# Windowed attention with MLP, then banded convolution with per-pixel generated kernels

A Trainium2 kernel in raw Bass, and a series of changes to it. Each change is traced through the code, then its result is given.

`mix_tokens` runs windowed attention and an MLP over 8-row tiles and writes a padded scratch image, which `convolve` processes in 16-row bands. In `convolve` each engine runs its own `step` under `pipelined`, with four bands in flight: `l` (pointwise), `m` (depthwise taps and coefficients), `n` (products) and `o` (the tail of the sums). For each of the 36 values of `q`, the tensor engine builds a kernel in `ps_k[q % 2]` and the vector engine multiplies it with `enh` into one of 12 `products` buffers. Vector or gpsimd merges add some pairs, and `add_term` accumulates the terms into `ps_t[j % 2]` by transposes. The scalar engine then copies each chunk out through `sum_out` and `chunk_out`; the order between engines comes from counting semaphores and from each engine's own program order.

## The inputs

The reference program's inputs, by name, type and shape:

~~~text
x: float32 [8, 128, 128, 128]
L0_conv_Wq: float32 [128, 128]
L0_conv_bq: float32 [128]
L0_conv_Wk: float32 [128, 128]
L0_conv_bk: float32 [128]
L0_conv_Wv: float32 [128, 128]
L0_conv_bv: float32 [128]
L0_conv_W1: float32 [256, 128]
L0_conv_b1: float32 [256]
L0_conv_W2: float32 [128, 256]
L0_conv_b2: float32 [128]
L1_conv_w_conv1_pw: float32 [128, 128, 1, 1]
L1_conv_b_conv1_pw: float32 [128]
L1_conv_w_conv1_dw: float32 [128, 1, 3, 3]
L1_conv_b_conv1_dw: float32 [128]
L1_conv_w_conv2_g: float32 [16, 8, 3, 3]
L1_conv_b_conv2_g: float32 [16]
L1_conv_w_conv2_pw: float32 [16, 8, 1, 1]
L1_conv_b_conv2_pw: float32 [16]
L1_conv_w_conv211: float32 [16, 128, 1, 1]
L1_conv_b_conv211: float32 [16]
L1_conv_attgamma: float32 [1, 16, 1, 1]
L1_conv_ga1: float32 [1, 128, 1, 1]
L1_conv_selfb: float32 [1, 16, 128]
L1_conv_selfw: float32 [1, 16, 2304]
~~~

## The kernel

This version passes the check below. Parts that the changes do not touch are left out, as marked.

~~~python
from contextlib import ExitStack
import concourse.bass as bass
from concourse import mybir
FP32 = mybir.dt.float32
FP32R = mybir.dt.float32r
ALU = mybir.AluOpType
ACT = mybir.ActivationFunctionType
AXIS_X = mybir.AxisListType.X
C = 128
H = W = 128
GS = 8
WIN = GS * GS
HID = 256
BANK = 512
TILES_PER_IMAGE = H // GS
PAIRS = W // GS // 2
HALF = W // 2
ROWS = 16
BANDS_PER_IMAGE = H // ROWS
PAD = 2
WP = W + 2
XROWS = ROWS + 4
EROWS = ROWS + 2
CHUNK_ROWS = BANK // W
CHUNKS = ROWS // CHUNK_ROWS
PW_CHUNKS = XROWS // CHUNK_ROWS
TAPS = 9
NSET = 16
Q = CHUNKS * TAPS
PRODUCTS = 12
TAP_BUFFERS = 4
HALVES = ((0, 10), (10, 18))
VECTOR_MERGES = tuple(TAPS * j + t for j in range(CHUNKS) for t in (0, 2)) + (4, 22)
POOL_MERGES = tuple(TAPS * j + 6 for j in range(CHUNKS))
OPS = [op for q in range(Q) for op in [("product", q)] + [("merge", q - 2)] * (q - 2 in VECTOR_MERGES)]
OP_COUNT = {op: i + 1 for i, op in enumerate(OPS)}
PARTNERS = {q + 1 for q in VECTOR_MERGES + POOL_MERGES}
TERMS = [q for q in range(Q) if q not in PARTNERS]
VECTOR_TERMS = [q for q in TERMS if q not in POOL_MERGES]
TERM_SLOT = {q: q + (7 if q in POOL_MERGES else 3 if q in VECTOR_MERGES else 1) for q in TERMS}
FIRST_TERM = [min((TERM_SLOT[q], q) for q in TERMS if q // TAPS == j)[1] for j in range(CHUNKS)]
LAST_TERM = [max((TERM_SLOT[q], q) for q in TERMS if q // TAPS == j)[1] for j in range(CHUNKS)]
TERM_COUNT = {q: i + 1 for i, q in enumerate(sorted(VECTOR_TERMS, key=lambda q: (TERM_SLOT[q], q)))}
BACK_SLOTS = [TERM_SLOT[LAST_TERM[j]] + 2 for j in range(CHUNKS)]
ATT_HIGH, ATT_LOW = 23.2, 25
CONV_SLOTS = 18
COEFFICIENT_SLOT = 21
PW_SLOTS = [25, 27, 29, 31, 33]
def at_least(engine, semaphore, value):
    if isinstance(value, int) and value <= 0:
        return
    engine.wait_ge(semaphore, value)
def pipelined(engine, steps, parts, step):
    def peeled(s):
        step([s - k if 0 <= s - k < steps else None for k in range(parts)], s % 2)
    for s in range(4):
        peeled(s)
    with engine.Fori(2, steps // 2) as i:
        for s in range(2):
            step([i * 2 + (s - k) for k in range(parts)], s)
    for s in range(steps, steps + parts - 1):
        peeled(s)
def window_pair(image_rows, pair):
    return image_rows[:, :, 2 * GS * pair:2 * GS * (pair + 1)].rearrange("c h (w v) -> c w h v", w=2)
def score_window(slot, half):
    group, odd = divmod(slot, 2)
    return 4 * group + ((3, 1) if odd else (0, 2))[half]
def windows(in_window_order):
    return in_window_order.rearrange("c w (h v) -> c w h v", v=GS)
def mix_tokens(nc, x, x2, Wq, bq, Wk, bk, Wv, bv, W1, b1, W2, b2):
    images = x.shape[0]
    tiles = images * TILES_PER_IMAGE
    scale = 1.0 / float(C) ** 0.5
    with ExitStack() as ctx:
        def sb(name, shape, dt=FP32):
            return ctx.enter_context(nc.sbuf_tensor(name, shape, dt))
        def bank(name, banks=1):
            return ctx.enter_context(nc.psum_tensor(name, [C, banks * BANK], FP32))
        def sem(name):
            return ctx.enter_context(nc.semaphore(name))
        raw = sb("raw", [C, 7, C])
        wT = sb("wT", [C, 7, C])
        ident = sb("ident", [C, C])
        bias_q, bias_k, bias_v, bias_2 = (sb(f"bias_{n}", [C, 1]) for n in "qkv2")
        bias_1 = sb("bias_1", [C, 2])
        zero_rows = sb("zero_rows", [C, images, PAD * W])
        xt = [sb(f"xt{p}", [C, GS, W]) for p in range(2)]
        xw = sb("xw", [C, 2 * PAIRS, WIN])
        q_sb = sb("q_sb", [C, 2 * PAIRS, WIN])
        k_sb = sb("k_sb", [C, 2 * PAIRS, WIN])
        vT = [sb(f"vT{p}", [C, PAIRS, C]) for p in range(2)]
        row_max = sb("row_max", [C, PAIRS])
        row_sum = sb("row_sum", [C, PAIRS])
        row_inv = sb("row_inv", [C, PAIRS])
        scores = sb("scores", [C, PAIRS, WIN])
        expd = sb("expd", [C, PAIRS, WIN])
        probs = sb("probs", [C, PAIRS, WIN])
        probsT = sb("probsT", [C, PAIRS, C])
        x1 = sb("x1", [C, GS, W])
        hidden = sb("hidden", [C, 2, 2, BANK])
        xo = [sb(f"xo{p}", [C, GS, W]) for p in range(2)]
        ring = [bank(f"ring{p}") for p in range(2)]
        ps_s = bank("ps_s")
        ps_ta = bank("ps_ta", 2)
        ps_w2 = bank("ps_w2", 2)
        loaded = sem("loaded")
        ident_zero, ident_ready = sem("ident_zero"), sem("ident_ready")
        zeros_ready, zeros_stored = sem("zeros_ready"), sem("zeros_stored")
        wt_done, wt_ready = sem("wt_done"), sem("wt_ready")
        xw_ready = sem("xw_ready")
        x_in = [sem(f"x_in{p}") for p in range(2)]
        stored = [sem(f"stored{p}") for p in range(2)]
        qkv_done, qkv_ready = sem("qkv_done"), sem("qkv_ready")
        s_done, maxed, centred, exp_done = sem("s_done"), sem("maxed"), sem("centred"), sem("exp_done")
# ... lines 115 to 117 left out
        def input_count(m, p):
            return (m - p) // 2 * 16 + 16 if isinstance(m, int) else (m - p) * 8 + 16
        def half(t, h):
            return t[:, :, HALF * h:HALF * (h + 1)]
        def x_tile(n):
            first = (n % TILES_PER_IMAGE) * GS
            return x[bass.ds(n // TILES_PER_IMAGE, 1), :, bass.ds(first, GS), :].rearrange("b c h w -> (b c) h w")
        def x2_tile(n):
            first = (n % TILES_PER_IMAGE) * GS + PAD
            return x2[bass.ds(n // TILES_PER_IMAGE, 1), :, bass.ds(first, GS), :].rearrange("b c h w -> (b c) h w")
        with nc.Block() as block:
            @block.sync
            def _(sp):
                for i, w in enumerate((Wq, Wk, Wv, W1[0:C, :], W1[C:HID, :], W2[:, 0:C], W2[:, C:HID])):
                    sp.dma_start(raw[:, i, :], w).then_inc(loaded, 16)
                for t, b in ((bias_q, bq), (bias_k, bk), (bias_v, bv), (bias_2, b2)):
# ... lines 134 to 141 left out
                def load_and_store(n, p, uses, more=True):
                    if more:
                        sp.wait_ge(x1_ready, 2 * n + 2)
                        sp.dma_start(xt[p][:, :, :], x_tile(n + 2)).then_inc(x_in[p], 16)
                    sp.wait_ge(xo_ready, 2 * n + 2)
                    sp.dma_start(x2_tile(n), xo[p][:, :, :]).then_inc(stored[p], 16)
# ... lines 148 to 164 left out
            def _(pe):
# ... lines 166 to 173 left out
                def project(m, p, which):
                    if which == 0:
                        at_least(pe, x_in[p], input_count(m, p))
                    for h in range(2):
                        if which == 0 and isinstance(m, int) and m == 1:
                            pe.wait_ge(qkv_ready, 5 + h)
                        elif which == 0:
                            at_least(pe, gelu_ready, 4 * m - 5 + h)
                        else:
                            pe.wait_ge(qkv_ready, 6 * m + 1 + h)
                        nc.tensor.matmul(ring[h][:, :], wT[:, which, :], half(xt[p], h), start=True, stop=True).then_inc(qkv_done, 1)
# ... lines 185 to 219 left out
                def mlp_up(n, front):
                    pe.wait_ge(x1_ready, 2 * n + 2)
                    for h in range(2):
                        for m in range(2):
                            if h == 1:
                                pe.wait_ge(gelu_ready, 4 * n + 1 + m)
                            elif front:
                                pe.wait_ge(qkv_ready, 6 * n + 11 + m)
                            else:
                                pe.wait_ge(gelu_ready, 4 * n - 1 + m)
                            nc.tensor.matmul(ring[m][:, :], wT[:, 3 + m, :], x1[:, 4 * h:4 * h + 4, :],
# ... lines 231 to 239 left out
                def step(items, p):
                    m, n = items
                    if m is not None:
                        project(m, p, 0)
                        project(m, p, 1)
                    if n is not None:
                        transpose_probs(n)
                    if m is not None:
                        values(m, p)
                    if n is not None:
                        attend(n, 1 - p)
                    if m is not None:
                        window_scores(m)
                    if n is not None:
                        mlp_up(n, m is not None)
                        mlp_down(n)
                pipelined(pe, tiles, 2, step)
            @block.scalar
            def _(act):
                act.wait_ge(loaded, 16 * 13)
                act.wait_ge(zeros_ready, 2)
                def step(items, p):
                    m, n = items
                    if m is not None:
                        at_least(act, s_done, m)
                        for i, (dst, bias) in enumerate(((q_sb, bias_q), (k_sb, bias_k))):
                            for h in range(2):
                                act.wait_ge(qkv_done, 6 * m + 2 * i + h + 1)
                                nc.scalar.activation(windows(dst[:, PAIRS * h:PAIRS * (h + 1), :]),
                                                     ring[h][:, :].rearrange("c (h w v) -> c w h v", h=GS, v=GS),
                                                     ACT.Identity, bias=bias[:, 0:1]).then_inc(qkv_ready, 1)
                    if n is not None:
                        act.wait_ge(t_done, n + 1)
                        at_least(act, av_done, 2 * n)
                        low = ps_ta[WIN:C, 0:BANK].rearrange("l (g b k) -> l g b k", b=2, k=WIN)
                        nc.scalar.activation(probsT[0:WIN, :, 0:WIN], ps_ta[0:WIN, 0:BANK].rearrange("l (j k) -> l j k", k=WIN), ACT.Copy)
                        for b in range(2):
                            a = nc.scalar.activation(probsT[WIN:C, b:PAIRS:2, WIN:C], low[:, :, 1 - b, :], ACT.Copy)
                        a.then_inc(probsT_ready, 1)
                    if m is not None:
                        for h in range(2):
                            act.wait_ge(qkv_done, 6 * m + 5 + h)
                            nc.scalar.activation(vT[p][:, 4 * h:4 * h + 4, :], ring[h][:, :].rearrange("c (h w) -> c h w", h=4),
                                                 ACT.Copy).then_inc(qkv_ready, 1)
                    if n is not None:
                        at_least(act, w2_done, 2 * n)
                        for h in range(2):
                            for i in range(2):
                                act.wait_ge(w1_done, 4 * n + 2 * h + i + 1)
                                nc.scalar.activation(hidden[:, h, i, :], ring[i][:, :], ACT.Gelu,
                                                     bias=bias_1[:, i:i + 1]).then_inc(gelu_ready, 1)
                    if m is not None:
                        act.wait_ge(centred, m + 1)
                        at_least(act, probs_ready, m)
                        nc.scalar.activation(expd[:, :, :], scores[:, :, :], ACT.Exp, scale=scale).then_inc(exp_done, 1)
                pipelined(act, tiles, 2, step)
            @block.vector
            def _(dve):
# ... lines 298 to 300 left out
                def stores_done(n, p):
                    if isinstance(n, int):
                        at_least(dve, stored[p], (n - p) // 2 * 16)
                    else:
                        dve.wait_ge(stored[p], (n - p) * 8)
                def step(items, p):
                    m, n = items
                    if m is not None:
                        dve.wait_ge(x_in[p], input_count(m, p))
                        at_least(dve, qkv_done, 6 * m)
                        nc.vector.tensor_copy(windows(xw[:, :, :]), xt[p][:, :, :].rearrange("c h (w v) -> c w h v", v=GS)).then_inc(xw_ready, 1)
                    if n is not None:
                        at_least(dve, w1_done, 4 * n)
                        at_least(dve, xo_ready, 2 * n)
                        for h in range(2):
                            dve.wait_ge(av_done, 2 * n + h + 1)
                            nc.vector.scalar_tensor_tensor(
                                out=half(x1, h), in0=ps_ta[:, BANK * h:BANK * (h + 1)].rearrange("c (h w) -> c h w", h=GS),
                                scalar=bias_v[:, 0:1], in1=half(xt[1 - p], h), op0=ALU.add, op1=ALU.add).then_inc(x1_ready, 1)
                    if m is not None:
                        s = ps_s[:, :].rearrange("k (j l) -> k j l", l=WIN)
                        dve.wait_ge(s_done, m + 1)
                        nc.vector.reduce_max(row_max[:, :], s, AXIS_X).then_inc(maxed, 1)
                        dve.wait_ge(maxed, m + 1)
                        at_least(dve, exp_done, m)
                        nc.vector.tensor_tensor(scores[:, :, :], s, row_max[:, :].unsqueeze(2).to_broadcast([C, PAIRS, WIN]),
                                                ALU.subtract).then_inc(centred, 1)
                    if n is not None:
                        stores_done(n, 1 - p)
                        for h in range(2):
                            dve.wait_ge(w2_done, 2 * n + h + 1)
                            nc.vector.scalar_tensor_tensor(
                                out=xo[1 - p][:, 4 * h:4 * h + 4, :], in0=ps_w2[:, BANK * h:BANK * (h + 1)].rearrange("c (h w) -> c h w", w=W),
                                scalar=bias_2[:, 0:1], in1=x1[:, 4 * h:4 * h + 4, :], op0=ALU.add, op1=ALU.add).then_inc(xo_ready, 1)
                    if m is not None:
                        dve.wait_ge(exp_done, m + 1)
                        nc.vector.reduce_sum(row_sum[:, :], expd[:, :, :], AXIS_X).then_inc(summed, 1)
                        dve.wait_ge(summed, m + 1)
                        nc.vector.reciprocal(row_inv[:, :], row_sum[:, :]).then_inc(inverted, 1)
                        dve.wait_ge(inverted, m + 1)
                        at_least(dve, t_done, m)
                        nc.vector.tensor_tensor(probs[:, :, :], expd[:, :, :], row_inv[:, :].unsqueeze(2).to_broadcast([C, PAIRS, WIN]),
                                                ALU.mult).then_inc(probs_ready, 1)
                pipelined(dve, tiles, 2, step)
def convolve(nc, x2, out, w_pw, b_pw, w_dw, b_dw, w_g, b_g, w_att, b_att, w_211, b_211, gamma, ga1, selfb, selfw):
    images = out.shape[0]
    bands = images * BANDS_PER_IMAGE
    SLOTS = 2 * TAPS + 1
    with ExitStack() as ctx:
        ctx.enter_context(nc.allow_non_contiguous_dma(reason="small transposed weights"))
        def sb(name, shape, dt=FP32):
            return ctx.enter_context(nc.sbuf_tensor(name, shape, dt))
        def bank(name, banks=1):
            return ctx.enter_context(nc.psum_tensor(name, [C, banks * BANK], FP32))
        def sem(name):
            return ctx.enter_context(nc.semaphore(name))
# ... lines 357 to 404 left out
        pool_merged, pool_term_done = sem("pool_merged"), sem("pool_term_done")
        sum_done, sumT_ready, back_done, out_ready = sem("sum_done"), sem("sumT_ready"), sem("back_done"), sem("out_ready")
        stored = [sem(f"chunk_stored{j}") for j in range(CHUNKS)]
        LOADS = 7 + CHUNKS * 5 + CHUNKS + 4 * 2
# ... lines 409 to 411 left out
        def rounds(n, p, each):
            return (n - p) // 2 * each if isinstance(n, int) else (n - p) * (each // 2)
        def x_band(n):
            return x2[bass.ds(n // BANDS_PER_IMAGE, 1), :, bass.ds((n % BANDS_PER_IMAGE) * ROWS, XROWS), :].rearrange("b c h w -> (b c) h w")
        def out_chunk(n, j):
            first = (n % BANDS_PER_IMAGE) * ROWS + CHUNK_ROWS * j
            return out[bass.ds(n // BANDS_PER_IMAGE, 1), :, bass.ds(first, CHUNK_ROWS), :].rearrange("b c h w -> (b c) h w")
        with nc.Block() as block:
            @block.sync
            def _(sp):
                sp.wait_ge(zeroed, 1)
                count = [0]
                def load(dst, src):
                    sp.dma_start(dst, src).then_inc(loaded, 16)
                    count[0] += 1
                def column(v):
                    return v.rearrange("(c a) -> c a", a=1)
# ... lines 429 to 448 left out
                def swap_channels(m, p, h):
                    sp.wait_ge(enh_ready, 2 * m + h + 1)
                    lo, hi = HALVES[h]
                    for i in range(2):
                        sp.dma_start(enh[p][i:C:2, 1, lo:hi, :], enh[p][1 - i:C:2, 0, lo:hi, :]).then_inc(swapped[p][h], 16)
                def loads(m, p):
                    at_least(sp, enh_x_ready, m - 1)
                    sp.dma_start(xin[p][:, :, 1:W + 1], x_band(m)).then_inc(x_in[p], 16)
# ... lines 457 to 464 left out
                def store(n, j):
                    sp.wait_ge(out_ready, CHUNKS * n + j + 1)
                    sp.dma_start(out_chunk(n, j), out_sb[:, CHUNK_ROWS * j:CHUNK_ROWS * (j + 1), :]).then_inc(stored[j], 16)
                def step(items, p):
                    l, m, n, o = items
                    b = 1 - p
                    if n is not None:
                        swap_channels(n, p, 1)
                    if o is not None:
                        store(o, CHUNKS - 1)
                    if l is not None:
                        loads(l, p)
                    if n is not None:
                        store(n, 0)
                    if m is not None:
                        swap_channels(m, b, 0)
                        attention_rows(m, b)
                    if n is not None:
                        store(n, 1)
                        store(n, 2)
# ... lines 485 to 488 left out
            def _(pool):
# ... lines 490 to 522 left out
                def add_input(n, p):
                    pool.wait_ge(dw_done, 2 * (TAPS - 1) * (n + 1))
                    at_least(pool, sum_done, CHUNKS * n)
                    nc.gpsimd.tensor_tensor(enh_x[:, :, :], enh[p][:, 0, 1:ROWS + 1, 1:W + 1],
                                            xin[p][:, 2:ROWS + 2, 1:W + 1], ALU.add).then_inc(enh_x_ready, 1)
                def merge(n, index):
                    q = POOL_MERGES[index]
                    pool.wait_ge(product_ready, len(OPS) * n + OP_COUNT["product", q + 1])
                    lead = products[:, q % PRODUCTS, :, :]
                    nc.gpsimd.tensor_tensor(lead, lead, products[:, (q + 1) % PRODUCTS, :, :], ALU.add).then_inc(pool_merged, 1)
                def step(items, p):
                    l, m, n, o = items
                    b = 1 - p
                    def taps(h, first, last):
                        if m is not None:
                            for t in range(first, last):
                                add_tap(m, b, h, t)
                    if o is not None:
                        merge(o, 3)
                    taps(0, 1, 3)
                    if n is not None:
                        add_input(n, p)
                        merge(n, 0)
                    taps(0, 3, 7)
                    if n is not None:
                        merge(n, 1)
                    taps(0, 7, TAPS)
                    taps(1, 1, 4)
                    if n is not None:
                        merge(n, 2)
                    taps(1, 4, TAPS)
                pipelined(pool, bands, 4, step)
            @block.tensor
            def _(pe):
                pe.wait_ge(loaded, 16 * (LOADS))
                pe.wait_ge(ident_ready, 1)
                nc.tensor.matmul(ps_m[:, 0:C], pw_raw[:, :], ident[:, :], is_transpose=True, start=True, stop=True).then_inc(pwT_done, 1)
                pe.wait_ge(basis_ready, 1)
                def pointwise(m, p, c):
                    if c == 0:
                        pe.wait_ge(x_in[p], rounds(m, p, 16) + 16)
                        at_least(pe, att_lo_ready, m)
                    else:
                        pe.wait_ge(e0_ready, PW_CHUNKS * m + c)
                    nc.tensor.matmul(ps_m[:, :], pwT[:, :], xin[p][:, CHUNK_ROWS * c:CHUNK_ROWS * (c + 1), 1:W + 1],
                                     start=True, stop=True).then_inc(pw_done, 1)
                def group_taps(m, p, first, last):
                    for i in range(first, last):
                        t, j = divmod(i, CHUNKS)
                        if i == 0:
                            pe.wait_ge(e0_ready, PW_CHUNKS * m + PW_CHUNKS)
                        dy, dx = divmod(t, 3)
                        r = 1 + CHUNK_ROWS * j + dy
                        mm = nc.tensor.matmul(ps_m[32 * j:32 * j + 32, :], gT[:, t, :], xin[p][:, r:r + CHUNK_ROWS, dx:dx + W],
                                              start=(t == 0), stop=(t == TAPS - 1))
                        if i == TAPS * CHUNKS - 1:
                            mm.then_inc(conv_done, 1)
                def coefficients(m):
                    pe.wait_ge(h_prod_ready, m + 1)
                    nc.tensor.matmul(ps_m[:, :], attA[:, :, :], h_prod[:, :], start=True, stop=False)
                    nc.tensor.matmul(ps_m[:, :], attB[:, :, :], h_sb[:, :], start=False, stop=True).then_inc(att_done, 1)
                def basis_kernels(n, p, q):
                    j, t = divmod(q, TAPS)
                    if q >= 2:
                        pe.wait_ge(product_ready, len(OPS) * n + OP_COUNT["product", q - 2])
                    else:
                        at_least(pe, product_ready, len(OPS) * (n - 1) + OP_COUNT["product", q + Q - 2])
                    for s in range(2):
                        mm = nc.tensor.matmul(ps_k[q % 2][:, BANK * s:BANK * (s + 1)], basis[:, 2 * t + s, :], att[p][:, j, :],
                                              start=True, stop=True)
                    mm.then_inc(k_done, 1)
                def add_term(n, q):
                    j = q // TAPS
                    if q in POOL_MERGES:
                        pe.wait_ge(pool_merged, len(POOL_MERGES) * n + POOL_MERGES.index(q) + 1)
                    else:
                        kind = "merge" if q in VECTOR_MERGES else "product"
                        pe.wait_ge(product_ready, len(OPS) * n + OP_COUNT[kind, q])
                    if q == FIRST_TERM[j]:
                        at_least(pe, sumT_ready, CHUNKS * n + j - 1)
                    for s in range(2):
                        for r in range(CHUNK_ROWS):
                            mm = nc.tensor.matmul(ps_t[j % 2][:, C * r:C * (r + 1)], products[:, q % PRODUCTS, s, C * r:C * (r + 1)],
                                                  ident[:, :], is_transpose=True, start=(q == FIRST_TERM[j] and s == 0 and r == 0),
                                                  stop=False, skip_group_check=True)
                    mm.then_inc(pool_term_done if q in POOL_MERGES else term_done, 1)
                    if q == LAST_TERM[j]:
                        if j == 0:
                            pe.wait_ge(enh_x_ready, n + 1)
                        for r in range(CHUNK_ROWS):
                            mm = nc.tensor.matmul(ps_t[j % 2][:, C * r:C * (r + 1)], enh_x[:, CHUNK_ROWS * j + r, :], ident[:, :],
                                                  is_transpose=True, start=False, stop=(r == CHUNK_ROWS - 1), skip_group_check=True)
                        mm.then_inc(sum_done, 1)
                def back(n, p, j):
                    at_least(pe, out_ready, CHUNKS * n + j)
                    nc.tensor.matmul(ps_f[:, :], basis[:, SLOTS - 1, :], att[p][:, j, :], start=True, stop=False, skip_group_check=True)
                    pe.wait_ge(sumT_ready, CHUNKS * n + j + 1)
                    for r in range(CHUNK_ROWS):
                        mm = nc.tensor.matmul(ps_f[:, C * r:C * (r + 1)], summedT[j % 2][:, C * r:C * (r + 1)], ident[:, :],
                                              is_transpose=True, start=False, stop=(r == CHUNK_ROWS - 1), skip_group_check=True)
                    mm.then_inc(back_done, 1)
                def step(items, p):
                    l, m, n, o = items
                    b = 1 - p
                    for q in range(Q):
                        if n is not None and q + 2 < Q:
                            basis_kernels(n, p, q + 2)
                        elif m is not None and q + 2 >= Q:
                            if q + 2 == Q:
                                pe.wait_ge(att_in[b], rounds(m, b, 256) + 256)
                            basis_kernels(m, b, q + 2 - Q)
                        for band, parity, slot in ((o, b, q + Q), (n, p, q)):
                            if band is not None:
                                for at in sorted(TERMS, key=lambda at: (TERM_SLOT[at], at)):
                                    if TERM_SLOT[at] == slot:
                                        add_term(band, at)
                                if slot in BACK_SLOTS:
                                    back(band, parity, BACK_SLOTS.index(slot))
                        if m is not None:
                            if q < CONV_SLOTS:
                                group_taps(m, b, 2 * q, 2 * q + 2)
                            if q == COEFFICIENT_SLOT:
                                coefficients(m)
                        if l is not None and q in PW_SLOTS:
                            pointwise(l, p, PW_SLOTS.index(q))
                pipelined(pe, bands, 4, step)
            @block.scalar
            def _(act):
                act.wait_ge(flags_ready, 1)
                def e0_rows(m, p, c):
                    act.wait_ge(pw_done, PW_CHUNKS * m + c + 1)
                    if c == 0:
                        at_least(act, tap_ready, 2 * TAPS * (m - 1))
                    ps = ps_m[:, :].rearrange("c (h w) -> c h w", w=W)
                    pieces = [(0, 4, bias_pw[:, 0:1])]
                    if c == 0:
                        pieces = [(0, 2, bias_top[:, bass.ds(m, 1)]), (2, 4, bias_pw[:, 0:1])]
                    if c == PW_CHUNKS - 1:
                        pieces = [(0, 2, bias_pw[:, 0:1]), (2, 4, bias_bottom[:, bass.ds(m, 1)])]
                    for lo, hi, bias in pieces:
                        a = nc.scalar.activation(e0[p][:, CHUNK_ROWS * c + lo:CHUNK_ROWS * c + hi, 1:W + 1], ps[:, lo:hi, :],
                                                 ACT.Identity, bias=bias)
                    a.then_inc(e0_ready, 1)
                def h_rows(m):
                    act.wait_ge(conv_done, m + 1)
                    nc.scalar.activation(h_sb[:, :], ps_m[:, :], ACT.Identity, bias=bias_h[:, 0:1]).then_inc(h_ready, 1)
                def att_high(m, p):
                    act.wait_ge(att_done, m + 1)
                    if isinstance(m, int) and m == 0:
                        pass
                    else:
                        act.wait_ge(att_in[1 - p], rounds(m - 1, 1 - p, 256) + 256)
                    nc.scalar.activation(att_hi[:, :], ps_m[:, :], ACT.Identity, bias=bias_att[:, 0:1]).then_inc(att_hi_ready, 1)
                def clear_outside(m, p, h):
                    act.wait_ge(dw_done, (TAPS - 1) * (2 * m + h + 1))
                    row, flag = ((0, flag_top), (EROWS - 1, flag_bottom))[h]
                    nc.scalar.activation(enh[p][:, 0, row, 1:W + 1], enh[p][:, 0, row, 1:W + 1], ACT.Copy,
                                         scale=flag[:, bass.ds(m, 1)]).then_inc(enh_ready, 1)
                def sum_out(n, j):
                    act.wait_ge(sum_done, CHUNKS * n + j + 1)
                    at_least(act, back_done, CHUNKS * n + j - 1)
                    nc.scalar.activation(summedT[j % 2][:, :], ps_t[j % 2][:, :], ACT.Copy).then_inc(sumT_ready, 1)
                def chunk_out(n, j):
                    act.wait_ge(back_done, CHUNKS * n + j + 1)
                    at_least(act, stored[j], 16 * n)
                    nc.scalar.activation(out_sb[:, CHUNK_ROWS * j:CHUNK_ROWS * (j + 1), :],
                                         ps_f[:, :].rearrange("c (h w) -> c h w", w=W), ACT.Copy).then_inc(out_ready, 1)
                def tap_product(m, p, h, t):
                    dy, dx = divmod(t, 3)
                    lo, hi = HALVES[h]
                    src = e0[p][:, lo + dy:hi + dy, dx:dx + W]
                    if t == 0:
                        if h == 0:
                            act.wait_ge(e0_ready, PW_CHUNKS * m + PW_CHUNKS)
                            at_least(act, enh_x_ready, m - 1)
                            for swap in swapped[p]:
                                at_least(act, swap, rounds(m, p, 32))
                            at_least(act, product_ready, len(OPS) * (m - 1))
                        nc.scalar.activation(enh[p][:, 0, lo:hi, 1:W + 1], src, ACT.Identity, bias=bias_dw[:, 0:1],
                                             scale=dw[:, 0:1]).then_inc(tap_ready, 1)
                    else:
                        add = (TAPS - 1) * h + t - 1
                        at_least(act, dw_done, 2 * (TAPS - 1) * m + add + 1 - TAP_BUFFERS)
                        nc.scalar.activation(tap_sb[add % TAP_BUFFERS][:, 0:hi - lo, :], src, ACT.Copy, scale=dw[:, t:t + 1]).then_inc(tap_ready, 1)
                TIMES = ([(at, tap_product, 1, (0, t)) for t, at in enumerate((0, 0.1, 2, 3, 10, 12, 13.5, 15, 17))] +
                         [(at, tap_product, 1, (1, t)) for t, at in enumerate((19.5, 20, 21.5, 23, 25, 27.5, 29, 30.5, 32))] +
                         [(TERM_SLOT[LAST_TERM[j]] + 1, sum_out, 2, (j,)) for j in range(CHUNKS)] +
                         [(BACK_SLOTS[j] + 1, chunk_out, 2, (j,)) for j in range(CHUNKS)] +
                         [(at + 1, e0_rows, 0, (c,)) for c, at in enumerate(PW_SLOTS)] +
                         [(CONV_SLOTS + 0.5, h_rows, 1, ()), (ATT_HIGH, att_high, 1, ()),
                          (22, clear_outside, 1, (0,)), (Q + 1, clear_outside, 1, (1,))])
                def step(items, p):
                    for at, action, part, args in sorted(TIMES, key=lambda entry: entry[0] % Q):
                        k = part + (at >= Q)
                        if items[k] is not None:
                            if action in (sum_out, chunk_out, h_rows):
                                action(items[k], *args)
                            else:
                                action(items[k], (p + k) % 2, *args)
                pipelined(act, bands, 4, step)
            @block.vector
            def _(dve):
                dve.wait_ge(loaded, 16 * (LOADS))
                dve.wait_ge(mask_step, 4)
                for t in range(TAPS):
                    nc.vector.tensor_scalar(gT[:, t, 0:NSET], g_mask[:, :], g_raw[:, t:t + 1], None, ALU.mult)
                nc.vector.tensor_tensor(attA[:, :, :], att_raw[:, :, :], att_gamma[:, :, :], ALU.mult)
                nc.vector.tensor_tensor(bias_att[:, :], gamma_col[:, :], b_att_col[:, :], ALU.mult)
                nc.vector.tensor_scalar(bias_top[:, :], flag_top[:, :], bias_pw[:, 0:1], None, ALU.mult)
                nc.vector.tensor_scalar(bias_bottom[:, :], flag_bottom[:, :], bias_pw[:, 0:1], None, ALU.mult).then_inc(flags_ready, 1)
                ga = ga_row[:, :].rearrange("n (g i) -> n g i", i=2)
                by_group = sw_raw[:, :].rearrange("n (g m) -> n g m", m=4 * TAPS)
                for t in range(TAPS):
                    for i in range(2):
                        for s in range(2):
                            col = 2 * TAPS * i + TAPS * (i ^ s) + t
                            nc.vector.tensor_tensor(basis_full[:, 2 * t + s, :].rearrange("n (g i) -> n g i", i=2)[:, :, i:i + 1],
                                                    by_group[:, :, col:col + 1], ga[:, :, i:i + 1], ALU.mult)
                nc.vector.tensor_tensor(basis_full[:, SLOTS - 1, :], sb_raw[:, :], ga_row[:, :], ALU.mult).then_inc(setup_step, 1)
                dve.wait_ge(setup_step, 1)
                nc.vector.tensor_copy(basis[:, :, :], basis_full[:, :, :]).then_inc(setup_step, 1)
                dve.wait_ge(setup_step, 2)
                for r in (32, 96):
                    nc.vector.tensor_tensor(basis[r:r + 32, :, :], basis_full[r:r + 32, :, :], basis[r:r + 32, :, :].bitcast(FP32),
                                            ALU.subtract)
                dve.wait_ge(pwT_done, 1)
                nc.vector.tensor_copy(pwT[:, :], ps_m[:, 0:C]).then_inc(basis_ready, 1)
                def buffer_free(n, q):
                    before, at = (n, q - PRODUCTS) if q >= PRODUCTS else (n - 1, q - PRODUCTS + Q)
                    if at in POOL_MERGES:
                        at_least(dve, pool_term_done, len(POOL_MERGES) * before + POOL_MERGES.index(at) + 1)
                    elif at in VECTOR_TERMS:
                        at_least(dve, term_done, len(VECTOR_TERMS) * before + TERM_COUNT[at])
                    elif at - 1 in POOL_MERGES:
                        at_least(dve, pool_merged, len(POOL_MERGES) * before + POOL_MERGES.index(at - 1) + 1)
                    else:
                        at_least(dve, product_ready, len(OPS) * before + OP_COUNT["merge", at - 1])
                def product(n, p, q):
                    j, t = divmod(q, TAPS)
                    dy, dx = divmod(t, 3)
                    r = CHUNK_ROWS * j + dy
                    dve.wait_ge(k_done, Q * n + q + 1)
                    buffer_free(n, q)
                    nc.vector.tensor_tensor(products[:, q % PRODUCTS, :, :].rearrange("c s (h w) -> c s h w", w=W),
                                            ps_k[q % 2][:, :].rearrange("c (s h w) -> c s h w", s=2, w=W),
                                            enh[p][:, :, r:r + CHUNK_ROWS, dx:dx + W], ALU.mult).then_inc(product_ready, 1)
                def merge(n, q):
                    dve.wait_ge(product_ready, len(OPS) * n + OP_COUNT["product", q + 1])
                    lead = products[:, q % PRODUCTS, :, :]
                    nc.vector.tensor_tensor(lead, lead, products[:, (q + 1) % PRODUCTS, :, :], ALU.add).then_inc(product_ready, 1)
                def step(items, p):
                    l, m, n, o = items
                    for q in range(Q):
                        if m is not None and q == 19:
                            dve.wait_ge(h_ready, m + 1)
                        if n is not None:
                            if q in (0, 2 * TAPS):
                                dve.wait_ge(swapped[p][q > 0], rounds(n, p, 32) + 32)
                            product(n, p, q)
                            if ("merge", q - 2) in OPS:
                                merge(n, q - 2)
                        if m is not None:
                            if q == 19:
                                nc.vector.stream_shuffle(h_up[:, :], h_sb[:, :],
                                                         [(i + NSET // 2) % 32 for i in range(32)]).then_inc(moved, 1)
                            if q == 20:
                                dve.wait_ge(moved, m + 1)
                                nc.vector.tensor_tensor(h_prod[:, :], h_sb[:, :], h_up[:, :], ALU.mult).then_inc(h_prod_ready, 1)
                            if q == ATT_LOW:
                                dve.wait_ge(att_hi_ready, m + 1)
                                nc.vector.scalar_tensor_tensor(out=att_lo[:, :], in0=ps_m[:, :], scalar=bias_att[:, 0:1],
                                                               in1=att_hi[:, :].bitcast(FP32), op0=ALU.add,
                                                               op1=ALU.subtract).then_inc(att_lo_ready, 1)
                pipelined(dve, bands, 4, step)
def build(nc, x, Wq, bq, Wk, bk, Wv, bv, W1, b1, W2, b2, w_pw, b_pw, w_dw, b_dw, w_g, b_g, w_att, b_att,
          w_211, b_211, gamma, ga1, selfb, selfw, out):
    scratch = nc.dram_tensor("layer0_out", (x.shape[0], C, H + 2 * PAD, W), FP32, kind="Internal").ap()
    mix_tokens(nc, x, scratch, Wq, bq, Wk, bk, Wv, bv, W1, b1, W2, b2)
    convolve(nc, scratch, out, w_pw, b_pw, w_dw, b_dw, w_g, b_g, w_att, b_att, w_211, b_211, gamma, ga1, selfb, selfw)
_INPUTS = ["x", "L0_conv_Wq", "L0_conv_bq", "L0_conv_Wk", "L0_conv_bk", "L0_conv_Wv", "L0_conv_bv", "L0_conv_W1",
           "L0_conv_b1", "L0_conv_W2", "L0_conv_b2", "L1_conv_w_conv1_pw", "L1_conv_b_conv1_pw", "L1_conv_w_conv1_dw",
           "L1_conv_b_conv1_dw", "L1_conv_w_conv2_g", "L1_conv_b_conv2_g", "L1_conv_w_conv2_pw", "L1_conv_b_conv2_pw",
           "L1_conv_w_conv211", "L1_conv_b_conv211", "L1_conv_attgamma", "L1_conv_ga1", "L1_conv_selfb", "L1_conv_selfw"]
def kernel(**inputs):
    import numpy as np
    import concourse.bacc as bacc
    from concourse.bass_utils import run_bass_kernel_spmd
    nc = bacc.Bacc("TRN2", target_bir_lowering=False, num_devices=1)
    arrays, args = {}, []
    for name in _INPUTS:
        a = np.ascontiguousarray(inputs[name])
        arrays[f"in_{name}"] = a
        args.append(nc.dram_tensor(f"in_{name}", a.shape, mybir.dt.from_np(a.dtype), kind="ExternalInput").ap())
    out = nc.dram_tensor("out", inputs["x"].shape, FP32, kind="ExternalOutput").ap()
    build(nc, *args, out)
    r = run_bass_kernel_spmd(nc, [arrays], core_ids=[0])
    return r.results[0]["out"]
~~~

## The check

Each version is built for the chip and then run in the instruction-level simulator with its race detector on. The run must end, and the outputs must be finite and agree with the reference within bounds. A version can fail by a data race (a PSUM bank conflict among them), a semaphore race, a deadlock, NaN or inf, wrong values, a read of memory that it has not written, or a refusal by the build. The simulator fills memory that was never written with NaN and refuses most reads of bytes that still belong to an earlier tile.

## Change 1, to the kernel above

~~~diff
--- before.py
+++ after.py
@@ -599,7 +599,7 @@
                         kind = "merge" if q in VECTOR_MERGES else "product"
                         pe.wait_ge(product_ready, len(OPS) * n + OP_COUNT[kind, q])
                     if q == FIRST_TERM[j]:
-                        at_least(pe, sumT_ready, CHUNKS * n + j - 1)
+                        at_least(pe, out_ready, CHUNKS * n + j - 1)
                     for s in range(2):
                         for r in range(CHUNK_ROWS):
                             mm = nc.tensor.matmul(ps_t[j % 2][:, C * r:C * (r + 1)], products[:, q % PRODUCTS, s, C * r:C * (r + 1)],
~~~

The wait before the first term of a chunk goes into ps_t[j % 2] now counts out_ready instead of sumT_ready, with the same value. Two things are to be checked: whether out_ready at that count implies that sum_out has finished reading the earlier chunk in ps_t[j % 2], and whether the back and chunk_out that raise out_ready to that count can always complete before add_term needs it.

Number the chunks i = `CHUNKS * n + j`. `sum_out` reads `ps_t[i % 2]` and raises `sumT_ready` to i + 1. `back` waits for that count before the transposes whose last one raises `back_done`, and `chunk_out` waits for `back_done` at i + 1 before it raises `out_ready` to i + 1. The new wait, `CHUNKS * n + j - 1`, is the value that chunk i - 2 produces, and that chunk used the same half of `ps_t`. The count therefore implies that its read is over.

First terms stand at slots 3, 12, 21 and 30, and `BACK_SLOTS` is [15, 24, 33, 42]. The term at 21 needs chunk 0 (back at 15) and the term at 30 needs chunk 1 (back at 24). The next band's slots 39 and 48 need chunks 2 and 3 (back at 33 and 42). Scalar entries ahead of `chunk_out` at 16, 25, 34 and 43 ask for no tensor slot past those backs, and `stored[j]` at `16 * n` concerns the previous band. Band 0 waits only for 1 and 2. So no count depends on the term that waits for it.

Verdict: it passes the check.

Result: the version passed the check.

## Change 2, to the kernel above

~~~diff
--- before.py
+++ after.py
@@ -30,22 +30,23 @@
 PRODUCTS = 12
 TAP_BUFFERS = 4
 HALVES = ((0, 10), (10, 18))
-VECTOR_MERGES = tuple(TAPS * j + t for j in range(CHUNKS) for t in (0, 2)) + (4, 22)
-POOL_MERGES = tuple(TAPS * j + 6 for j in range(CHUNKS))
+VECTOR_MERGES = (0, 2, 9, 11, 18, 20, 27, 29, 4, 22)
+POOL_MERGES = (6, 15, 24, 33)
 OPS = [op for q in range(Q) for op in [("product", q)] + [("merge", q - 2)] * (q - 2 in VECTOR_MERGES)]
 OP_COUNT = {op: i + 1 for i, op in enumerate(OPS)}
 PARTNERS = {q + 1 for q in VECTOR_MERGES + POOL_MERGES}
 TERMS = [q for q in range(Q) if q not in PARTNERS]
 VECTOR_TERMS = [q for q in TERMS if q not in POOL_MERGES]
-TERM_SLOT = {q: q + (7 if q in POOL_MERGES else 3 if q in VECTOR_MERGES else 1) for q in TERMS}
+TERM_SLOT = dict(zip(TERMS, (4, 7, 10, 16, 12, 14, 18, 19, 19, 22, 21, 21, 24, 26, 31, 27, 30, 34, 35, 37, 41, 38)))
 FIRST_TERM = [min((TERM_SLOT[q], q) for q in TERMS if q // TAPS == j)[1] for j in range(CHUNKS)]
 LAST_TERM = [max((TERM_SLOT[q], q) for q in TERMS if q // TAPS == j)[1] for j in range(CHUNKS)]
 TERM_COUNT = {q: i + 1 for i, q in enumerate(sorted(VECTOR_TERMS, key=lambda q: (TERM_SLOT[q], q)))}
-BACK_SLOTS = [TERM_SLOT[LAST_TERM[j]] + 2 for j in range(CHUNKS)]
-ATT_HIGH, ATT_LOW = 23.2, 25
-CONV_SLOTS = 18
-COEFFICIENT_SLOT = 21
-PW_SLOTS = [25, 27, 29, 31, 33]
+BACK_SLOTS = [20, 25, 36, 45]
+SHUFFLE_SLOT = 20
+ATT_HIGH, ATT_LOW = 24.5, 26
+CONV_SLOTS = [2, 3, 3, 3, 5, 6, 8, 9, 10, 10, 11, 12, 12, 13, 15, 17, 19, 20]
+COEFFICIENT_SLOT = 23
+PW_SLOTS = [28, 29, 30, 32, 37]
 def at_least(engine, semaphore, value):
     if isinstance(value, int) and value <= 0:
         return
@@ -639,8 +640,9 @@
                                 if slot in BACK_SLOTS:
                                     back(band, parity, BACK_SLOTS.index(slot))
                         if m is not None:
-                            if q < CONV_SLOTS:
-                                group_taps(m, b, 2 * q, 2 * q + 2)
+                            for k, at in enumerate(CONV_SLOTS):
+                                if at == q:
+                                    group_taps(m, b, 2 * k, 2 * k + 2)
                             if q == COEFFICIENT_SLOT:
                                 coefficients(m)
                         if l is not None and q in PW_SLOTS:
@@ -709,7 +711,7 @@
                          [(TERM_SLOT[LAST_TERM[j]] + 1, sum_out, 2, (j,)) for j in range(CHUNKS)] +
                          [(BACK_SLOTS[j] + 1, chunk_out, 2, (j,)) for j in range(CHUNKS)] +
                          [(at + 1, e0_rows, 0, (c,)) for c, at in enumerate(PW_SLOTS)] +
-                         [(CONV_SLOTS + 0.5, h_rows, 1, ()), (ATT_HIGH, att_high, 1, ()),
+                         [(CONV_SLOTS[-1] + 0.5, h_rows, 1, ()), (ATT_HIGH, att_high, 1, ()),
                           (22, clear_outside, 1, (0,)), (Q + 1, clear_outside, 1, (1,))])
                 def step(items, p):
                     for at, action, part, args in sorted(TIMES, key=lambda entry: entry[0] % Q):
@@ -773,7 +775,7 @@
                 def step(items, p):
                     l, m, n, o = items
                     for q in range(Q):
-                        if m is not None and q == 19:
+                        if m is not None and q == SHUFFLE_SLOT:
                             dve.wait_ge(h_ready, m + 1)
                         if n is not None:
                             if q in (0, 2 * TAPS):
@@ -782,10 +784,10 @@
                             if ("merge", q - 2) in OPS:
                                 merge(n, q - 2)
                         if m is not None:
-                            if q == 19:
+                            if q == SHUFFLE_SLOT:
                                 nc.vector.stream_shuffle(h_up[:, :], h_sb[:, :],
                                                          [(i + NSET // 2) % 32 for i in range(32)]).then_inc(moved, 1)
-                            if q == 20:
+                            if q == SHUFFLE_SLOT + 1:
                                 dve.wait_ge(moved, m + 1)
                                 nc.vector.tensor_tensor(h_prod[:, :], h_sb[:, :], h_up[:, :], ALU.mult).then_inc(h_prod_ready, 1)
                             if q == ATT_LOW:
~~~

The schedule becomes hand-written tables: new TERM_SLOT, BACK_SLOTS, CONV_SLOTS and PW_SLOTS, with the shuffle, coefficients and attention steps moved later. Two things are to be checked: whether the last group_taps can issue without needing a product that the vector engine holds behind its h_ready wait, and whether every entry of PW_SLOTS is a q that the tensor engine's loop reaches, so that all five pointwise calls issue.

`CONV_SLOTS` ends at 20, so the `group_taps` that raises `conv_done` stands in loop 20, behind `basis_kernels(n, p, 22)`, which waits for product 20. The vector engine waits for `h_ready` at `q == SHUFFLE_SLOT`, 20, before that product, and `h_rows` needs `conv_done`. This closes a circle once `n` exists, which is first in the third step (`n` = 0, `m` = 1).

`PW_SLOTS` is [28, 29, 30, 32, 37], while `for q in range(Q)` ends at 35. `q in PW_SLOTS` holds four times, so band 0 raises `pw_done` to 4, and `e0_rows` raises `e0_ready` to 4.

The second step has `l` = 1 and `m` = 0. At `q` = 2 the tensor engine enters `group_taps` and waits for `e0_ready` at 5. The scalar engine's first entry, `tap_product` with `t` = 0, also waits for 5, and the fifth `e0_rows` sorts behind it and would itself need `pw_done` at 5. No instruction can raise either count, so `clear_outside` never raises `enh_ready` for `swap_channels`. All stop one step before the first circle could form.

Verdict: it deadlocks.

Result: the version deadlocked.

~~~text
DeadlockException: Deadlock detected!
simulate(): machine quiescent with 56 timeline(s) still parked — deadlock:
  core 0 I-1222: parked on SemWait { wait: SyncWait { sync_type: semaphore, id: 152, ant_name: Some("enh_ready"), wait_mode: sem_ge_imm, wait_value: Some(1), wait_reg: None }, receive_overhead_ns: 0 }
  core 0 I-1626: parked on SemWait { wait: SyncWait { sync_type: semaphore, id: 150, ant_name: Some("tap_ready"), wait_mode: sem_ge_imm, wait_value: Some(2), wait_reg: None }, receive_overhead_ns: 35 }
  core 0 I-1628: parked on DeviceAcquire { device: Engine { engine: Pool, component: WAIT_STAGE }, role: OTHER, parts: DeviceParts { mask: 65535, mode: 0 } }
  core 0 I-2165: parked on DeviceAcquire { device: Engine { engine: PE, component: WAIT_STAGE }, role: OTHER, parts: DeviceParts { mask: 65535, mode: 0 } }
[cut]
~~~

## Change 3, to the kernel above

~~~diff
--- before.py
+++ after.py
@@ -30,22 +30,23 @@
 PRODUCTS = 12
 TAP_BUFFERS = 4
 HALVES = ((0, 10), (10, 18))
-VECTOR_MERGES = tuple(TAPS * j + t for j in range(CHUNKS) for t in (0, 2)) + (4, 22)
-POOL_MERGES = tuple(TAPS * j + 6 for j in range(CHUNKS))
+VECTOR_MERGES = (0, 2, 9, 11, 18, 20, 27, 29, 4, 22)
+POOL_MERGES = (6, 15, 24, 33)
 OPS = [op for q in range(Q) for op in [("product", q)] + [("merge", q - 2)] * (q - 2 in VECTOR_MERGES)]
 OP_COUNT = {op: i + 1 for i, op in enumerate(OPS)}
 PARTNERS = {q + 1 for q in VECTOR_MERGES + POOL_MERGES}
 TERMS = [q for q in range(Q) if q not in PARTNERS]
 VECTOR_TERMS = [q for q in TERMS if q not in POOL_MERGES]
-TERM_SLOT = {q: q + (7 if q in POOL_MERGES else 3 if q in VECTOR_MERGES else 1) for q in TERMS}
+TERM_SLOT = dict(zip(TERMS, (5, 9, 11, 18, 12, 16, 19, 19, 19, 22, 21, 21, 25, 26, 31, 28, 30, 36, 37, 37, 42, 39)))
 FIRST_TERM = [min((TERM_SLOT[q], q) for q in TERMS if q // TAPS == j)[1] for j in range(CHUNKS)]
 LAST_TERM = [max((TERM_SLOT[q], q) for q in TERMS if q // TAPS == j)[1] for j in range(CHUNKS)]
 TERM_COUNT = {q: i + 1 for i, q in enumerate(sorted(VECTOR_TERMS, key=lambda q: (TERM_SLOT[q], q)))}
-BACK_SLOTS = [TERM_SLOT[LAST_TERM[j]] + 2 for j in range(CHUNKS)]
-ATT_HIGH, ATT_LOW = 23.2, 25
-CONV_SLOTS = 18
-COEFFICIENT_SLOT = 21
-PW_SLOTS = [25, 27, 29, 31, 33]
+BACK_SLOTS = [20, 24, 33, 46]
+SHUFFLE_SLOT = 20
+ATT_HIGH, ATT_LOW = 24.5, 26
+CONV_SLOTS = [2, 2, 3, 3, 4, 4, 5, 5, 8, 10, 10, 12, 12, 12, 13, 14, 15, 17]
+COEFFICIENT_SLOT = 23
+PW_SLOTS = [27, 29, 30, 32, 34]
 def at_least(engine, semaphore, value):
     if isinstance(value, int) and value <= 0:
         return
@@ -639,8 +640,9 @@
                                 if slot in BACK_SLOTS:
                                     back(band, parity, BACK_SLOTS.index(slot))
                         if m is not None:
-                            if q < CONV_SLOTS:
-                                group_taps(m, b, 2 * q, 2 * q + 2)
+                            for k, at in enumerate(CONV_SLOTS):
+                                if at == q:
+                                    group_taps(m, b, 2 * k, 2 * k + 2)
                             if q == COEFFICIENT_SLOT:
                                 coefficients(m)
                         if l is not None and q in PW_SLOTS:
@@ -709,7 +711,7 @@
                          [(TERM_SLOT[LAST_TERM[j]] + 1, sum_out, 2, (j,)) for j in range(CHUNKS)] +
                          [(BACK_SLOTS[j] + 1, chunk_out, 2, (j,)) for j in range(CHUNKS)] +
                          [(at + 1, e0_rows, 0, (c,)) for c, at in enumerate(PW_SLOTS)] +
-                         [(CONV_SLOTS + 0.5, h_rows, 1, ()), (ATT_HIGH, att_high, 1, ()),
+                         [(CONV_SLOTS[-1] + 0.5, h_rows, 1, ()), (ATT_HIGH, att_high, 1, ()),
                           (22, clear_outside, 1, (0,)), (Q + 1, clear_outside, 1, (1,))])
                 def step(items, p):
                     for at, action, part, args in sorted(TIMES, key=lambda entry: entry[0] % Q):
@@ -773,7 +775,7 @@
                 def step(items, p):
                     l, m, n, o = items
                     for q in range(Q):
-                        if m is not None and q == 19:
+                        if m is not None and q == SHUFFLE_SLOT:
                             dve.wait_ge(h_ready, m + 1)
                         if n is not None:
                             if q in (0, 2 * TAPS):
@@ -782,10 +784,10 @@
                             if ("merge", q - 2) in OPS:
                                 merge(n, q - 2)
                         if m is not None:
-                            if q == 19:
+                            if q == SHUFFLE_SLOT:
                                 nc.vector.stream_shuffle(h_up[:, :], h_sb[:, :],
                                                          [(i + NSET // 2) % 32 for i in range(32)]).then_inc(moved, 1)
-                            if q == 20:
+                            if q == SHUFFLE_SLOT + 1:
                                 dve.wait_ge(moved, m + 1)
                                 nc.vector.tensor_tensor(h_prod[:, :], h_sb[:, :], h_up[:, :], ALU.mult).then_inc(h_prod_ready, 1)
                             if q == ATT_LOW:
~~~

The computed slots give way to literal tables for terms, back and convolution work, PW_SLOTS gets new entries, and the shuffle, coefficients and attention steps move later. Two things are to be checked: whether each add_term issues before basis_kernels waits on the product that reuses its products buffer through buffer_free, and whether the last group_taps issues before the tensor engine needs a product placed behind the h_ready wait.

`TERMS` begins 0, 2, 4, 6, so the fourth entry sets `TERM_SLOT[6]` to 18. Product 18 goes into buffer 18 % 12 = 6, which held product 6. For `at` = 6 `buffer_free` waits for `pool_term_done` at 1, and the first call to raise it is `add_term(0, 6)`, in tensor loop 18.

That loop opens with `basis_kernels(n, p, 20)`, which waits for `product_ready` at `OP_COUNT["product", 18]`, or 24. In the first step with `n` = 0 the vector engine has issued product 17, count 23, and stops at product 18 for `pool_term_done`. The tensor engine stops at 24, ahead of the `add_term` that would raise it. The circle is closed. `sum_out(0, 0)` then waits for `sum_done`, the scalar engine's later taps never run for gpsimd, and `store(0, 0)` waits for `out_ready`. Every other term has a slot at most 9 past its `q`.

The second place holds: `CONV_SLOTS` ends at 17, where the tensor engine has needed nothing past product 17, and the `h_ready` wait stands before product 20. The version deadlocks on the buffer.

Verdict: it deadlocks.

Result: the version deadlocked.

~~~text
DeadlockException: Deadlock detected!
simulate(): machine quiescent with 49 timeline(s) still parked — deadlock:
  core 0 I-1248: parked on SemWait { wait: SyncWait { sync_type: semaphore, id: 166, ant_name: Some("out_ready"), wait_mode: sem_ge_imm, wait_value: Some(1), wait_reg: None }, receive_overhead_ns: 0 }
  core 0 I-1703: parked on SemWait { wait: SyncWait { sync_type: semaphore, id: 150, ant_name: Some("tap_ready"), wait_mode: sem_ge_imm, wait_value: Some(29), wait_reg: None }, receive_overhead_ns: 8 }
  core 0 I-2359: parked on DeviceAcquire { device: Engine { engine: PE, component: WAIT_STAGE }, role: OTHER, parts: DeviceParts { mask: 65535, mode: 0 } }
[cut]
~~~

## Change 4, to the kernel above

~~~diff
--- before.py
+++ after.py
@@ -30,22 +30,22 @@
 PRODUCTS = 12
 TAP_BUFFERS = 4
 HALVES = ((0, 10), (10, 18))
-VECTOR_MERGES = tuple(TAPS * j + t for j in range(CHUNKS) for t in (0, 2)) + (4, 22)
-POOL_MERGES = tuple(TAPS * j + 6 for j in range(CHUNKS))
+VECTOR_MERGES = (0, 2, 9, 11, 18, 20, 27, 29, 4, 22)
+POOL_MERGES = (6, 15, 24, 33)
 OPS = [op for q in range(Q) for op in [("product", q)] + [("merge", q - 2)] * (q - 2 in VECTOR_MERGES)]
 OP_COUNT = {op: i + 1 for i, op in enumerate(OPS)}
 PARTNERS = {q + 1 for q in VECTOR_MERGES + POOL_MERGES}
 TERMS = [q for q in range(Q) if q not in PARTNERS]
 VECTOR_TERMS = [q for q in TERMS if q not in POOL_MERGES]
-TERM_SLOT = {q: q + (7 if q in POOL_MERGES else 3 if q in VECTOR_MERGES else 1) for q in TERMS}
+TERM_SLOT = dict(zip(TERMS, (5, 8, 10, 16, 12, 14, 18, 19, 19, 23, 22, 23, 24, 27, 32, 28, 30, 36, 37, 37, 42, 39)))
 FIRST_TERM = [min((TERM_SLOT[q], q) for q in TERMS if q // TAPS == j)[1] for j in range(CHUNKS)]
 LAST_TERM = [max((TERM_SLOT[q], q) for q in TERMS if q // TAPS == j)[1] for j in range(CHUNKS)]
 TERM_COUNT = {q: i + 1 for i, q in enumerate(sorted(VECTOR_TERMS, key=lambda q: (TERM_SLOT[q], q)))}
-BACK_SLOTS = [TERM_SLOT[LAST_TERM[j]] + 2 for j in range(CHUNKS)]
+BACK_SLOTS = [20, 25, 35, 46]
 ATT_HIGH, ATT_LOW = 23.2, 25
-CONV_SLOTS = 18
+CONV_SLOTS = [1, 2, 3, 3, 4, 4, 5, 7, 9, 10, 11, 12, 12, 13, 13, 15, 18, 19]
 COEFFICIENT_SLOT = 21
-PW_SLOTS = [25, 27, 29, 31, 33]
+PW_SLOTS = [25, 28, 29, 31, 33]
 def at_least(engine, semaphore, value):
     if isinstance(value, int) and value <= 0:
         return
@@ -639,8 +639,9 @@
                                 if slot in BACK_SLOTS:
                                     back(band, parity, BACK_SLOTS.index(slot))
                         if m is not None:
-                            if q < CONV_SLOTS:
-                                group_taps(m, b, 2 * q, 2 * q + 2)
+                            for k, at in enumerate(CONV_SLOTS):
+                                if at == q:
+                                    group_taps(m, b, 2 * k, 2 * k + 2)
                             if q == COEFFICIENT_SLOT:
                                 coefficients(m)
                         if l is not None and q in PW_SLOTS:
@@ -709,7 +710,7 @@
                          [(TERM_SLOT[LAST_TERM[j]] + 1, sum_out, 2, (j,)) for j in range(CHUNKS)] +
                          [(BACK_SLOTS[j] + 1, chunk_out, 2, (j,)) for j in range(CHUNKS)] +
                          [(at + 1, e0_rows, 0, (c,)) for c, at in enumerate(PW_SLOTS)] +
-                         [(CONV_SLOTS + 0.5, h_rows, 1, ()), (ATT_HIGH, att_high, 1, ()),
+                         [(CONV_SLOTS[-1] + 0.5, h_rows, 1, ()), (ATT_HIGH, att_high, 1, ()),
                           (22, clear_outside, 1, (0,)), (Q + 1, clear_outside, 1, (1,))])
                 def step(items, p):
                     for at, action, part, args in sorted(TIMES, key=lambda entry: entry[0] % Q):
~~~

Literal tables replace the computed TERM_SLOT, BACK_SLOTS and convolution slots and shift one PW_SLOTS entry, while the shuffle, coefficients and attention slots stay. Two things are to be checked: whether each add_term releases its products buffer before basis_kernels waits on the product that reuses it, and whether the final group_taps can raise conv_done without first needing a product that follows the vector engine's h_ready wait.

Tensor loop `q` + 12 opens by waiting for product `q` + 12, whose `buffer_free` needs term `q`; a term must therefore stand at a slot below `q` + 12. The widest entries are term 6 at 16 (10 past its `q`) and term 33 at 42 (9 past). The others are at most 8 past, so every buffer is released in time.

`CONV_SLOTS` ends at 19. In `step` the tensor engine's loop 19 first calls `basis_kernels(n, p, 21)`, which waits for `product_ready` at `OP_COUNT["product", 19]` = 25 for `n` = 0. Only after that does `group_taps(m, b, 34, 36)` issue and raise `conv_done`.

The vector engine at `q == 19` runs `dve.wait_ge(h_ready, m + 1)` before `product(n, p, 19)`, so `product_ready` stays at 24. With `m` = 1, `h_ready` at 2 comes from `h_rows(1)`, which waits for `conv_done` at 2. That increment stands behind the tensor engine's wait for 25. The circle closes in the first step that has both `m` and `n`; the scalar engine's later taps and band 0's first `chunk_out` never run.

Verdict: it deadlocks.

Result: the version deadlocked.

~~~text
DeadlockException: Deadlock detected!
simulate(): machine quiescent with 46 timeline(s) still parked — deadlock:
  core 0 I-1248: parked on SemWait { wait: SyncWait { sync_type: semaphore, id: 166, ant_name: Some("out_ready"), wait_mode: sem_ge_imm, wait_value: Some(1), wait_reg: None }, receive_overhead_ns: 0 }
  core 0 I-1703: parked on SemWait { wait: SyncWait { sync_type: semaphore, id: 150, ant_name: Some("tap_ready"), wait_mode: sem_ge_imm, wait_value: Some(29), wait_reg: None }, receive_overhead_ns: 8 }
  core 0 I-2383: parked on DeviceAcquire { device: Engine { engine: PE, component: WAIT_STAGE }, role: OTHER, parts: DeviceParts { mask: 65535, mode: 0 } }
[cut]
~~~

## Change 5, to the kernel above

~~~diff
--- before.py
+++ after.py
@@ -30,22 +30,23 @@
 PRODUCTS = 12
 TAP_BUFFERS = 4
 HALVES = ((0, 10), (10, 18))
-VECTOR_MERGES = tuple(TAPS * j + t for j in range(CHUNKS) for t in (0, 2)) + (4, 22)
-POOL_MERGES = tuple(TAPS * j + 6 for j in range(CHUNKS))
+VECTOR_MERGES = (0, 2, 9, 11, 18, 20, 27, 29, 4, 22)
+POOL_MERGES = (6, 15, 24, 33)
 OPS = [op for q in range(Q) for op in [("product", q)] + [("merge", q - 2)] * (q - 2 in VECTOR_MERGES)]
 OP_COUNT = {op: i + 1 for i, op in enumerate(OPS)}
 PARTNERS = {q + 1 for q in VECTOR_MERGES + POOL_MERGES}
 TERMS = [q for q in range(Q) if q not in PARTNERS]
 VECTOR_TERMS = [q for q in TERMS if q not in POOL_MERGES]
-TERM_SLOT = {q: q + (7 if q in POOL_MERGES else 3 if q in VECTOR_MERGES else 1) for q in TERMS}
+TERM_SLOT = dict(zip(TERMS, (3, 6, 8, 13, 10, 12, 14, 16, 19, 23, 19, 21, 24, 25, 31, 28, 30, 33, 34, 37, 41, 38)))
 FIRST_TERM = [min((TERM_SLOT[q], q) for q in TERMS if q // TAPS == j)[1] for j in range(CHUNKS)]
 LAST_TERM = [max((TERM_SLOT[q], q) for q in TERMS if q // TAPS == j)[1] for j in range(CHUNKS)]
 TERM_COUNT = {q: i + 1 for i, q in enumerate(sorted(VECTOR_TERMS, key=lambda q: (TERM_SLOT[q], q)))}
-BACK_SLOTS = [TERM_SLOT[LAST_TERM[j]] + 2 for j in range(CHUNKS)]
-ATT_HIGH, ATT_LOW = 23.2, 25
-CONV_SLOTS = 18
-COEFFICIENT_SLOT = 21
-PW_SLOTS = [25, 27, 29, 31, 33]
+BACK_SLOTS = [20, 24, 33, 46]
+SHUFFLE_SLOT = 20
+ATT_HIGH, ATT_LOW = 24.5, 26
+CONV_SLOTS = [2, 2, 3, 3, 4, 4, 5, 5, 8, 10, 10, 12, 12, 12, 13, 14, 15, 17]
+COEFFICIENT_SLOT = 23
+PW_SLOTS = [27, 29, 30, 32, 34]
 def at_least(engine, semaphore, value):
     if isinstance(value, int) and value <= 0:
         return
@@ -639,8 +640,9 @@
                                 if slot in BACK_SLOTS:
                                     back(band, parity, BACK_SLOTS.index(slot))
                         if m is not None:
-                            if q < CONV_SLOTS:
-                                group_taps(m, b, 2 * q, 2 * q + 2)
+                            for k, at in enumerate(CONV_SLOTS):
+                                if at == q:
+                                    group_taps(m, b, 2 * k, 2 * k + 2)
                             if q == COEFFICIENT_SLOT:
                                 coefficients(m)
                         if l is not None and q in PW_SLOTS:
@@ -709,7 +711,7 @@
                          [(TERM_SLOT[LAST_TERM[j]] + 1, sum_out, 2, (j,)) for j in range(CHUNKS)] +
                          [(BACK_SLOTS[j] + 1, chunk_out, 2, (j,)) for j in range(CHUNKS)] +
                          [(at + 1, e0_rows, 0, (c,)) for c, at in enumerate(PW_SLOTS)] +
-                         [(CONV_SLOTS + 0.5, h_rows, 1, ()), (ATT_HIGH, att_high, 1, ()),
+                         [(CONV_SLOTS[-1] + 0.5, h_rows, 1, ()), (ATT_HIGH, att_high, 1, ()),
                           (22, clear_outside, 1, (0,)), (Q + 1, clear_outside, 1, (1,))])
                 def step(items, p):
                     for at, action, part, args in sorted(TIMES, key=lambda entry: entry[0] % Q):
@@ -773,7 +775,7 @@
                 def step(items, p):
                     l, m, n, o = items
                     for q in range(Q):
-                        if m is not None and q == 19:
+                        if m is not None and q == SHUFFLE_SLOT:
                             dve.wait_ge(h_ready, m + 1)
                         if n is not None:
                             if q in (0, 2 * TAPS):
@@ -782,10 +784,10 @@
                             if ("merge", q - 2) in OPS:
                                 merge(n, q - 2)
                         if m is not None:
-                            if q == 19:
+                            if q == SHUFFLE_SLOT:
                                 nc.vector.stream_shuffle(h_up[:, :], h_sb[:, :],
                                                          [(i + NSET // 2) % 32 for i in range(32)]).then_inc(moved, 1)
-                            if q == 20:
+                            if q == SHUFFLE_SLOT + 1:
                                 dve.wait_ge(moved, m + 1)
                                 nc.vector.tensor_tensor(h_prod[:, :], h_sb[:, :], h_up[:, :], ALU.mult).then_inc(h_prod_ready, 1)
                             if q == ATT_LOW:
~~~

Literal tables replace the computed term, back and convolution slots, PW_SLOTS gets new entries, and the shuffle, coefficients and attention steps move later. Two things are to be checked: whether the last group_taps issues before the tensor engine needs a product behind the vector engine's h_ready wait, and whether each add_term frees its products buffer before basis_kernels waits on the product that buffer_free holds for it.

`CONV_SLOTS` ends at 17. Loop 17 of the tensor engine opens with `basis_kernels(n, p, 19)`, which waits for product 17, and terms at slots up to 17 need nothing later than product 17. The vector engine waits for `h_ready` at `SHUFFLE_SLOT`, 20, ahead of product 20, and the scalar entry `h_rows` stands at 17.5. So `conv_done` is raised and `h_ready` reached while products 18 and 19 are still free to run.

Loop `q` + 12 waits for product `q` + 12, which `buffer_free` ties to term `q`, so each slot must stay below `q` + 12. The widest are term 15 at 23 and term 33 at 41, both 8 past. Terms 6 and 24 are 7 past at 13 and 31, and no other exceeds 5.

The moved steps follow in order: `h_prod` at `q` = 21, `coefficients` at 23, `att_high` at 24.5, `ATT_LOW` at 26 and the first `pointwise` at 27, which waits for `att_lo_ready`. `PW_SLOTS` ends at 34, inside `range(Q)`. First terms at 21 and 30 follow `sum_out` at 14 and 24, and the next band's at 39 and 48 follow it at 32 and 42.

Verdict: it passes the check.

Result: the version passed the check.

## Change 6, to the kernel above

~~~diff
--- before.py
+++ after.py
@@ -37,7 +37,7 @@
 PARTNERS = {q + 1 for q in VECTOR_MERGES + POOL_MERGES}
 TERMS = [q for q in range(Q) if q not in PARTNERS]
 VECTOR_TERMS = [q for q in TERMS if q not in POOL_MERGES]
-TERM_SLOT = {q: q + (7 if q in POOL_MERGES else 3 if q in VECTOR_MERGES else 1) for q in TERMS}
+TERM_SLOT = dict(zip(TERMS, (4, 7, 10, 16, 12, 14, 18, 19, 19, 22, 21, 21, 24, 26, 31, 27, 30, 34, 35, 37, 41, 38)))
 FIRST_TERM = [min((TERM_SLOT[q], q) for q in TERMS if q // TAPS == j)[1] for j in range(CHUNKS)]
 LAST_TERM = [max((TERM_SLOT[q], q) for q in TERMS if q // TAPS == j)[1] for j in range(CHUNKS)]
 TERM_COUNT = {q: i + 1 for i, q in enumerate(sorted(VECTOR_TERMS, key=lambda q: (TERM_SLOT[q], q)))}
~~~

TERM_SLOT becomes a literal table that places most terms later, and BACK_SLOTS and the sum_out and chunk_out times, still computed from it, move with it. Two things are to be checked: whether each add_term frees its products buffer before basis_kernels waits on the product that reuses it, and whether TERM_COUNT matches the order of term_done increments when slots past Q interleave with the next band.

Tensor loop `q` + 12 begins by waiting for product `q` + 12, and `buffer_free` holds that product for term `q`. The slot of term `q` must therefore be below `q` + 12. Term 6 at 16 is 10 past, term 33 at 41 is 8 past, and the others are at most 7 past. Product 18, for one, needs `pool_term_done` from slot 16, two loops before the tensor engine asks for it.

`TERM_COUNT` sorts the 18 vector terms by (`TERM_SLOT`, `q`), the same key that orders `add_term`. Past slot 35 stand terms 32 and 35 at 37 and 38; term 33 counts on `pool_term_done`. They issue for `o` in loops 1 and 2 of the next step, before the next band's first term at slot 4. Counts 17 and 18 thus precede the next band's 1, and the Trainium skill's TensorE page says that matmuls complete in program order.

`BACK_SLOTS` becomes [18, 24, 33, 43] and `sum_out` stands at 17, 23, 32 and 42. First terms at 21, 30, 40 and 50 come after the `sum_out` that frees their half of `ps_t`.

Verdict: it passes the check.

Result: the version passed the check.

## Change 7, on top of change 5

~~~diff
--- before.py
+++ after.py
@@ -37,7 +37,7 @@
 PARTNERS = {q + 1 for q in VECTOR_MERGES + POOL_MERGES}
 TERMS = [q for q in range(Q) if q not in PARTNERS]
 VECTOR_TERMS = [q for q in TERMS if q not in POOL_MERGES]
-TERM_SLOT = dict(zip(TERMS, (3, 6, 8, 13, 10, 12, 14, 16, 19, 23, 19, 21, 24, 25, 31, 28, 30, 33, 34, 37, 41, 38)))
+TERM_SLOT = dict(zip(TERMS, (5, 9, 11, 18, 12, 16, 19, 19, 19, 22, 21, 21, 25, 26, 31, 28, 30, 36, 37, 37, 42, 39)))
 FIRST_TERM = [min((TERM_SLOT[q], q) for q in TERMS if q // TAPS == j)[1] for j in range(CHUNKS)]
 LAST_TERM = [max((TERM_SLOT[q], q) for q in TERMS if q // TAPS == j)[1] for j in range(CHUNKS)]
 TERM_COUNT = {q: i + 1 for i, q in enumerate(sorted(VECTOR_TERMS, key=lambda q: (TERM_SLOT[q], q)))}
@@ -784,10 +784,10 @@
                             if ("merge", q - 2) in OPS:
                                 merge(n, q - 2)
                         if m is not None:
-                            if q == SHUFFLE_SLOT:
+                            if q == 19:
                                 nc.vector.stream_shuffle(h_up[:, :], h_sb[:, :],
                                                          [(i + NSET // 2) % 32 for i in range(32)]).then_inc(moved, 1)
-                            if q == SHUFFLE_SLOT + 1:
+                            if q == 20:
                                 dve.wait_ge(moved, m + 1)
                                 nc.vector.tensor_tensor(h_prod[:, :], h_sb[:, :], h_up[:, :], ALU.mult).then_inc(h_prod_ready, 1)
                             if q == ATT_LOW:
~~~

TERM_SLOT gets another set of literal slots, and stream_shuffle and the h_prod multiply move to q == 19 and q == 20 while the h_ready wait stays at SHUFFLE_SLOT. Two things are to be checked: whether h_rows has written h_sb for the band before stream_shuffle reads it, and whether each add_term issues before basis_kernels waits on the product that reuses its products buffer.

The only printed write of `h_sb` is the activation in `h_rows`, which waits for `conv_done` and raises `h_ready`. `dve.wait_ge(h_ready, m + 1)` stands at `q == SHUFFLE_SLOT`, which is 20. The `stream_shuffle` that reads `h_sb` now stands at `q == 19`, one iteration ahead of that wait.

In the second step `m` = 0 and `n` is None, so the vector engine has no product and no wait between its setup and `q == 19`. Its last setup copy raises `basis_ready`, and the tensor engine waits for that before any `pointwise`; `group_taps` follows five `e0_rows` later still. `stream_shuffle` therefore reads `h_sb` before `h_rows(0)` has written it. Of the vector engine's two reads of `h_sb`, the later wait at 20 covers only the `h_prod` multiply.

The term table holds a second fault. Term 6 stands at slot 18, and loop 18 first waits for product 18, which `buffer_free` holds for that term's `pool_term_done`. This circle needs `n` = 0, in the third step, so the unwritten read of the second step comes first.

Verdict: it reads memory that it has not written, or goes out of bounds.

Result: the version read memory that it had not written, or went out of bounds.

~~~text
RuntimeError: Attempt to read data for sbuf tensor h_sb (id: 68) accessed memory that's uninitialized
~~~
